# A change to a kernel

A Trainium2 kernel in raw Bass. Each change is traced through the code before it is run; then its result is given, and at the end why.

## The inputs

From the reference program:

~~~python
kernel_name = 'mk_flamingo_gated_d2_seqx_r8_40d270'
~~~

The reference program's inputs, by name, type and shape:

~~~text
x: float32 [8, 128, 512]
ctx_4096: float32 [8, 128, 512]
mask_BxSxS2_bk0: bool [8, 128, 128]
g_xattn: float32 [2]
g_ffn: float32 [2]
L0_xattn_position_bias: float32 [32, 128, 128]
L0_xattn_ln_weight: float32 [512]
L0_xattn_w_q: float32 [4096, 512]
L0_xattn_w_k: float32 [4096, 512]
L0_xattn_w_v: float32 [4096, 512]
L0_xattn_w_out: float32 [512, 4096]
L0_ffn_qweight: int32 [8, 512, 16]
L0_ffn_lut4: float32 [512, 16]
L0_ffn_lut8: float32 [512, 256]
L0_ffn_bias: float32 [512]
L1_xattn_Wq: float32 [512, 4096]
L1_xattn_Wk: float32 [512, 1024]
L1_xattn_Wv: float32 [512, 1024]
L1_xattn_Wo: float32 [4096, 512]
L1_xattn_q_norm_w: float32 [128]
L1_xattn_k_norm_w: float32 [128]
L1_ffn_weight: float16 [512, 512]
L1_ffn_bias: float16 [1, 512]
~~~

## The kernel

This version passes the check below. Parts that the changes do not touch are left out, as marked.

~~~python
import concourse.bass as bass
from concourse import mybir
from contextlib import ExitStack
fp32 = mybir.dt.float32
fp32r = mybir.dt.float32r
fp16 = mybir.dt.float16
bf16 = mybir.dt.bfloat16
i32 = mybir.dt.int32
u8 = mybir.dt.uint8
ALU = mybir.AluOpType
ACT = mybir.ActivationFunctionType
AX = mybir.AxisListType
P = 128
B = 8
D = 512
C = D // P
H = 32
KV = 8
GQ = H // KV
NG = H // 2
U = 64
FIRST_ORDER = (2, 3, 4, 0, 1)
BODY = 8
TL = U // BODY
LO_BITS, HI_BITS = 4, 8
EST_T = 64.0
EPS_LN, EPS_RMS, EPS_QK = 1e-5, 1e-5, 1e-6
NEG = 1e30
W1 = 5 * 1024
def wait(eng, sem, count):
    if not (isinstance(count, int) and count < 1):
        eng.wait_ge(sem, count)
def build(nc, x, ctx_t, mask, gates, w0, bias0, lnw, qweight, lut4, lut8, ffn0_bias, w1, qk_norm, ffn1_w, ffn1_bias, out):
    stack = ExitStack()
    with stack:
# ... lines 36 to 39 left out
        xr = keep("residual", [P, B, D], fp32)
# ... lines 41 to 46 left out
        tg = keep("tg", [P, 4], fp32)
        stats = keep("stats", [P, B, 6], fp32)
        mv = keep("mv", [P, B, 2], fp32)
        ve = keep("ve", [P, 2, B], fp32)
        roots = keep("roots", [P, 2, B], fp32)
        rstd, scale0 = roots[:, 0, :], roots[:, 1, :]
        half = keep("half", [P, B], fp32)
# ... lines 54 to 107 left out
        stage1 = tmp("stage1", [P, 2, 1024], fp32)
# ... lines 109 to 143 left out
        by_chunk = lambda ap: ap.rearrange("p (c n) -> p c n", c=C)
        fw_hi, fw_lo = by_chunk(w1_hi[:, 1, 0:2048]), by_chunk(w1_lo[:, 1, 0:2048])
# ... lines 146 to 151 stand in the diff
            if phase_no < 3:
# ... lines 153 to 159 stand in the diff
        (x_in0, x_in1, x_in2, x_in3, x_in4, x_in5, x_in6, x_in7) = x_in = sems(" ".join(f"x_in{b}" for b in range(B)))
        gate_in, lnw_in, mask_in, quant_in, fbias_in, const_done = sems(
# ... lines 162 to 165 left out
        (ve_done, rstd_done, z_done, xt_ps, xt_hi_done, xt_lo_done) = sems(
            "ve_done rstd_done z_done xt_ps xt_hi_done xt_lo_done")
# ... lines 168 to 172 left out
        (added, max_done, recip_done, rn_done, pt_done, ot_lo_done, acc_done) = sems(
# ... lines 174 to 179 left out
        wlt_ps, fw_hi_done, fw_lo_done, fw_in = sems("wlt_ps fw_hi_done fw_lo_done fw_in")
        fy_ps, facc_done, out_done = sems("fy_ps facc_done out_done")
        w1_in, w1_hi_done, w1_lo_done = (sems(" ".join(f"{n}{w}" for w in range(5))) for n in ("w1_in_", "w1_hi_", "w1_lo_"))
        kv1, q1, tk1, tq1, s1, d1, o1, y1 = sems("kv1 q1 tk1 tq1 s1 d1 o1 y1")
        (ksq1, qc1, qsq1, qh1, kh1, e1, ph1, oh1) = sems("ksq1 qc1 qsq1 qh1 kh1 e1 ph1 oh1")
        (vl1, kms1, ks1, qss1, qms1, ql1, kl1, nm1, nb1s, rn1s, pl1, ol1, acc1) = sems(
# ... lines 186 to 192 left out
        tok = lambda b: slice(b * P, (b + 1) * P)
        by4 = lambda ap: ap.rearrange("p (a n) -> p a n", a=4)
# ... lines 195 to 199 left out
        def _(sp):
            sp.dma_start(tg[:, :], gates.to_broadcast([P, 4])).then_inc(gate_in, 16)
# ... lines 202 to 205 left out
            def load_rows(b):
                sp.dma_start(xr[:, b, :], x[b, :, :]).then_inc(x_in[b], 16)
# ... lines 208 to 246 left out
            def load1(n, piece):
                sp.dma_start(stage1[:, piece % 2, :], w1[n, piece, :, :]).then_inc(w1_in[piece], 16)
            sp.wait_ge(acc_done, U)
# ... lines 250 to 261 left out
            sp.wait_ge(w1_lo_done[4], KV - 1)
            sp.wait_ge(w1_lo_done[3], KV - 1)
            sp.dma_start(stage1[:, :, :].bitcast(fp16)[:, 0, :], ffn1_w).then_inc(fw_in, 16)
            sp.dma_start(fbias16, ffn1_bias.to_broadcast([P, D])).then_inc(fbias_in, 16)
            for b in range(B):
                sp.wait_ge(facc_done, B + b + 1)
                sp.dma_start(out[b, :, :], xr[:, b, :]).then_inc(out_done, 16)
            sp.wait_ge(out_done, 16 * B)
        @block.gpsimd
        def _(pool):
            pool.memset(ident[:, :], 0.0).then_inc(ident_done, 1)
            pool.memset(half[:, :], -0.5).then_inc(half_done, 1)
# ... lines 274 to 276 left out
            pool.iota(shifts[:, :], pattern=[[1, 32]], base=0, channel_multiplier=0).then_inc(const_done, 1)
            def rsqrt(dst, src, exponent, ready, count, done):
# ... lines 279 to 286 stand in the diff
                pool.tensor_tensor(xr[:, b, :], xr[:, b, :], row, ALU.add).then_inc(biased, 1)
            def weighted(b):
                pool.wait_ge(z_scaled, b + 1)
                pool.tensor_tensor(z_rows(0, b), z_rows(0, b), lnw_bc, ALU.mult).then_inc(z0_done, 1)
            pool.wait_ge(half_done, 1)
            pool.wait_ge(lnw_in, 16)
            row_roots(0, 0)
            weighted(0)
            weighted(1)
            row_roots(0, 1)
# ... lines 297 to 302 left out
            def slot(t, j, tail=False):
                i, n, p, parity = BODY * t + j, 2 * t + j // 4, j % 4, (j // 4) % 2
                first = isinstance(t, int) and t == 0
                last = isinstance(t, int) and t == TL - 1
                if not tail:
                    if p == 0:
                        pool.wait_ge(bias_in[parity], 16 * (t + 1))
                    wait(pool, added, i - 1)
                    pool.tensor_tensor(
# ... lines 312 to 314 left out
                        ALU.add).then_inc(bm_done, 1)
                if not (first and j == 0):
                    pool.wait_ge(rn_done, i)
                    pool.tensor_tensor(by4(pr), by4(pr), rn[:, :].unsqueeze(2).to_broadcast([P, 4, P]),
                                       ALU.mult).then_inc(norm_done, 1)
                if first and j == 0:
                    row_roots(0, 3)
                    weighted(6)
                    weighted(7)
                if first and 1 <= j <= B // 2:
                    pool.wait_ge(base_ready, 2)
# ... lines 326 to 331 stand in the diff
                for j in range(BODY):
                    slot(t, j)
            for j in range(BODY):
                slot(TL - 1, j)
            slot(TL - 1, BODY, tail=True)
            def first_low(k):
                piece = FIRST_ORDER[k]
                cols = slice(1024 * piece, 1024 * (piece + 1))
# ... lines 340 to 346 stand in the diff
            add_bias(1, 0, fbias[:, :])
            add_bias(1, 1, fbias[:, :])
            row_roots(1, 2)
            add_bias(1, 2, fbias[:, :])
            add_bias(1, 3, fbias[:, :])
            row_roots(1, 3)
# ... lines 353 to 371 left out
            def slot1(t, j, tail=False):
                i = BODY * t + j
                first = isinstance(t, int) and t == 0
                last = isinstance(t, int) and t == TL - 1
                if not (first and j == 0):
                    pool.wait_ge(rn1s, i)
                    for half_p, done in ((0, pn1a), (2, pn1b)):
                        pool.tensor_tensor(p1[:, half_p:half_p + 2, :], p1[:, half_p:half_p + 2, :],
                                           rn1[:, half_p:half_p + 2].unsqueeze(2).to_broadcast([P, 2, 256]),
                                           ALU.mult).then_inc(done, 1)
# ... lines 382 to 384 left out
                if last and not tail:
# ... lines 386 to 388 left out
                    if j in (3, 5, 7):
                        row_roots(3, (j - 3) // 2)
# ... lines 391 to 393 left out
                for j in range(BODY):
                    slot1(t, j)
# ... lines 396 to 405 stand in the diff
            act.wait_ge(gate_in, 16)
            nc.scalar.activation(tg[:, :], tg[:, :], ACT.Tanh).then_inc(tanh_done, 1)
            def transposed_hi(phase_no, b):
                act.wait_ge(xt_ps, B * phase_no + b + 1)
                nc.scalar.activation(xt_hi[:, :, tok(b)], by4(bank[XT_BANK[phase_no][b]][:, :]),
                                     ACT.Copy).then_inc(xt_hi_done, 1)
# ... lines 412 to 426 left out
            def exponentials(count):
                act.wait_ge(max_done, count)
                wait(act, pt_ps, count - 1)
# ... lines 430 to 433 left out
            def output_hi(count, j):
                act.wait_ge(o_ps, count)
                wait(act, y_ps, count - 2)
                nc.scalar.activation(ot0_hi[:, j % 2, :], OB[:, :], ACT.Copy).then_inc(ot_hi_done, 1)
            def slot(t, j):
                i, n, p, parity = BODY * t + j, 2 * t + j // 4, j % 4, (j // 4) % 2
                first = isinstance(t, int) and t == 0
                last = isinstance(t, int) and t == TL - 1
                if not (first and j == 0):
                    exponentials(i)
                def next_weight():
                    act.wait_ge(w_in[p], 16 * (n + 2))
                    wait(act, (q_ps, k_ps, v_ps, y_ps)[p], 4 * n)
# ... lines 447 to 450 left out
                wait(act, s_ps, i)
# ... lines 452 to 455 left out
                wait(act, o_ps, i - 1)
# ... lines 457 to 473 left out
            def weight_hi(c):
                act.wait_ge(wlt_ps, c + 1)
                nc.scalar.activation(fw_hi[:, c, :], bank[WLT_BANK[c]][:, :], ACT.Copy).then_inc(fw_hi_done, 1)
            def first_rounded(k):
                piece = FIRST_ORDER[k]
                cols = slice(1024 * piece, 1024 * (piece + 1))
# ... lines 480 to 483 left out
            weight_hi(0)
            weight_hi(1)
# ... lines 486 to 497 stand in the diff
                transposed_hi(1, b)
            with act.If(some_high(act)):
                for c in range(C):
                    act.wait_ge(hi_wt, c + 1)
                    nc.scalar.activation(fw8_hi[:, c, :], bank[4 + c][:, :], ACT.Copy).then_inc(hi_fw_hi, 1)
# ... lines 503 to 519 left out
            def exponentials1(count, parity):
                act.wait_ge(nb1s, count)
                wait(act, d1, count - 1)
# ... lines 523 to 526 left out
                last_op.then_inc(e1, 1)
            def probabilities_hi(count):
                act.wait_ge(d1, count)
                wait(act, o1, count - 1)
                for kc in range(2):
                    last_op = nc.scalar.activation(pt_hi[:, kc, :], (T0B, T1B)[kc][:, :], ACT.Copy)
                last_op.then_inc(ph1, 1)
            def output1_hi(count):
                act.wait_ge(o1, count)
                wait(act, y1, count - 1)
                nc.scalar.activation(ot1_hi[:, :], O1B[:, :], ACT.Copy).then_inc(oh1, 1)
            def slot1(t, j):
                i = BODY * t + j
                first = isinstance(t, int) and t == 0
                last = isinstance(t, int) and t == TL - 1
# ... lines 542 to 550 left out
                if not (last and j == BODY - 1):
                    wait(act, o1, i - 2)
                    kv_out(i + 2, (j + 1) % 4)
# ... lines 554 to 559 stand in the diff
                    q_out(i + 2)
                if first and j == 0:
                    transposed_hi(2, 6)
                    transposed_hi(2, 7)
                if not (first and j == 0):
                    output1_hi(i)
                if last and j >= 4:
                    act.wait_ge(fw_in, 16)
                    act.wait_ge(y1, U - BODY)
                    nc.scalar.activation(fw1[:, j - 4, :], by4(stage1[:, :, :].bitcast(fp16)[:, 0, :])[:, j - 4, :],
                                         ACT.Copy).then_inc(fw_hi_done, 1)
            for j in range(BODY):
                slot1(0, j)
            with act.Fori(1, TL - 1) as t:
                for j in range(BODY):
# ... lines 575 to 588 stand in the diff
            steps = [0]
            def link(op):
                steps[0] += 1
# ... lines 592 to 618 stand in the diff
                                        ALU.subtract, ALU.mult).then_inc(done, 1)
            def first_weight_lo(w):
# ... lines 621 to 623 left out
            def context_lo(p):
                pair = slice(2 * p * P, 2 * (p + 1) * P)
                dve.wait_ge(ctx_hi_done, p + 1)
                nc.vector.tensor_tensor(ct_lo[:, :, pair], ctx_raw[p], ct_hi[:, :, pair].bitcast(fp32),
# ... lines 628 to 644 left out
            nc.vector.tensor_scalar(negm[:, :, :], by_batch, NEG, -NEG, ALU.mult, ALU.add).then_inc(negm_done, 1)
# ... lines 646 to 649 left out
            def residual_factors():
                dve.wait_ge(tanh_done, 1)
                dve.wait_ge(rstd_done, 4)
                link(nc.vector.tensor_tensor(base_b[:, :], mv[:, :, 0], rstd[:, :], ALU.mult))
                nc.vector.tensor_scalar(base_s[:, :], rstd[:, :], tg[:, 0:1], 1.0, ALU.mult, ALU.add).then_inc(base_ready, 1)
                link(nc.vector.tensor_scalar(base_b[:, :], base_b[:, :], -1.0, None, ALU.mult))
                nc.vector.tensor_scalar(base_b[:, :], base_b[:, :], tg[:, 0:1], None, ALU.mult).then_inc(base_ready, 1)
# ... lines 657 to 682 left out
            def dequantise(code, c, count):
                wait(dve, wl_done, count - 1)
                nc.vector.tensor_scalar(eq[:, :], idx[:, c, :], codes[:, bass.ds(code, 1)],
                                        lut[:, c, bass.ds(code, 1)], ALU.is_equal, ALU.mult).then_inc(eq_done, 1)
                dve.wait_ge(eq_done, count)
                nc.vector.tensor_tensor(wl[:, c, :], wl[:, c, :], eq[:, :], ALU.add).then_inc(wl_done, 1)
            def maxima(count, parity):
                dve.wait_ge(s_ps, count)
                dve.wait_ge(bm_done, count)
                wait(dve, exp_done, count - 1)
                nc.vector.tensor_tensor(sc, SB[:, :], bm[:, parity, :], ALU.add).then_inc(added, 1)
                dve.wait_ge(added, count)
                nc.vector.tensor_reduce(nmax[:, :], by4(sc), axis=AX.X, op=ALU.max, negate=True).then_inc(max_done, 1)
            def accumulate(count, pair):
# ... lines 697 to 699 left out
                nc.vector.scalar_tensor_tensor(out=xr[:, pair + 1, :], in0=YB[:, :], scalar=tg[:, 0:1],
                                               in1=xr[:, pair + 1, :], op0=ALU.mult, op1=ALU.add).then_inc(acc_done, 1)
            def inverse_sums(count, pair):
# ... lines 703 to 705 left out
                nc.vector.tensor_tensor(by2(rn[:, :]), by2(rn[:, :]),
                                        valid[:, pair:pair + 2].unsqueeze(1).to_broadcast([P, 2, 2]),
                                        ALU.mult).then_inc(rn_done, 1)
            def probabilities_out(count):
                dve.wait_ge(pt_ps, count)
                wait(dve, o_ps, count - 1)
# ... lines 712 to 716 left out
            def slot(t, j):
                i, n, p, parity = BODY * t + j, 2 * t + j // 4, j % 4, (j // 4) % 2
                first = isinstance(t, int) and t == 0
                last = isinstance(t, int) and t == TL - 1
                lag1 = not (first and j < 1)
# ... lines 722 to 728 left out
                if lag1:
                    maxima(i, (j - 1) % 2)
                if not (first and j < 3):
# ... lines 732 to 737 stand in the diff
                    nc.vector.tensor_reduce(valid[:, :], by_batch, axis=AX.X, op=ALU.max).then_inc(valid_done, 1)
                    dve.wait_ge(valid_done, 1)
                if lag1:
                    inverse_sums(i, 2 * ((j - 1) % 4))
                if first and j == 0:
                    row_stats(0, 3)
                    normed_rows(0, 6)
                    normed_rows(0, 7)
                if not (last and j >= 4) and not (first and j == 0):
# ... lines 747 to 780 left out
            def weight_lo(c):
                dve.wait_ge(fw_hi_done, c + 1)
                nc.vector.tensor_tensor(fw_lo[:, c, :], bank[WLT_BANK[c]][:, :], fw_hi[:, c, :].bitcast(fp32),
                                        ALU.subtract).then_inc(fw_lo_done, 1)
            def feed_forward(phase_no, gate, b):
# ... lines 786 to 792 stand in the diff
                link(nc.vector.tensor_tensor(norm_sq[:, part], mv[:, part, 1], rstd[:, part], ALU.mult))
                link(nc.vector.tensor_tensor(norm_sq[:, part], norm_sq[:, part], rstd[:, part], ALU.mult))
                link(nc.vector.tensor_scalar(gate_hi[:, part], norm_sq[:, part], float(D), EST_T ** 2, ALU.mult, ALU.is_gt))
                link(nc.vector.tensor_scalar(gate_lo[:, part], gate_hi[:, part], -1.0, 1.0, ALU.mult, ALU.add))
                if part.stop == B:
                    nc.vector.tensor_reduce(any_hi[:, 0:1], gate_hi[:, :], axis=AX.X, op=ALU.max).then_inc(any_done, 1)
                    dve.wait_ge(any_done, 1)
                    link(nc.vector.tensor_scalar(gate_hi[:, :], gate_hi[:, :], tg[:, 2:3], None, ALU.mult))
                link(nc.vector.tensor_scalar(gate_lo[:, part], gate_lo[:, part], tg[:, 2:3], None, ALU.mult))
            def low_forward(b):
# ... lines 803 to 823 stand in the diff
            dve.wait_ge(acc_done, U - 1)
            row_stats(1, 2)
            token_gates(slice(0, 4))
            accumulate(U, 6)
            dve.wait_ge(acc_done, U)
            row_stats(1, 3)
            transposed_lo(1, 2)
            transposed_lo(1, 3)
            normed_rows(1, 4)
            normed_rows(1, 5)
            low_forward(0)
            token_gates(slice(4, B))
# ... lines 836 to 846 left out
            with dve.If(some_high(dve)):
# ... lines 848 to 854 left out
                dve.wait_ge(facc_done, 4)
# ... lines 856 to 861 left out
                with dve.Fori(0, 2 ** HI_BITS) as code:
                    for c in range(C):
                        dve.wait_ge(hi_add, C * code + c + 1)
                        nc.vector.tensor_scalar(eq8[:, :], idx8[:, c, :], code_now[:, :], lut8_sb[:, c, bass.ds(code, 1)],
                                                ALU.is_equal, ALU.mult).then_inc(hi_eq, 1)
                        dve.wait_ge(hi_eq, C * code + c + 1)
                        nc.vector.tensor_tensor(wl8[:, c, :], wl8[:, c, :], eq8[:, :], ALU.add).then_inc(hi_add, 1)
                    nc.vector.tensor_scalar(code_now[:, :], code_now[:, :], 1.0, None, ALU.add).then_inc(hi_chain, 1)
# ... lines 870 to 874 left out
                for b in range(B):
                    dve.wait_ge(hi_y, b + 1)
                    nc.vector.scalar_tensor_tensor(out=xr[:, b, :], in0=bank[2 + b % 2][:, :], scalar=gate_hi[:, b:b + 1],
                                                   in1=xr[:, b, :], op0=ALU.mult, op1=ALU.add).then_inc(hi_acc, 1)
                dve.wait_ge(hi_acc, B)
            dve.wait_ge(facc_done, 2)
# ... lines 881 to 885 left out
            dve.wait_ge(facc_done, 4)
# ... lines 887 to 893 left out
            dve.wait_ge(facc_done, 6)
            row_stats(2, 2)
            dve.wait_ge(facc_done, B)
            row_stats(2, 3)
            def split_hi(n, piece, parity):
                dve.wait_ge(w1_in[piece], 16 * n)
                cols = slice(1024 * piece, 1024 * (piece + 1))
                nc.vector.tensor_scalar(w1_hi[:, parity, cols], stage1[:, piece % 2, :], 1.0, None,
                                        ALU.mult).then_inc(w1_hi_done[piece], 1)
# ... lines 903 to 907 left out
            def k_mean(count):
                dve.wait_ge(ksq1, count)
                nc.vector.tensor_scalar(k_ms[:, :], k_ss[:, :], 1.0 / P, EPS_QK, ALU.mult, ALU.add).then_inc(kms1, 1)
# ... lines 911 to 920 left out
            def q_mean(count):
                dve.wait_ge(qsq1, count)
                nc.vector.tensor_reduce(q_ss[:, :], by4(q_sq[:, :]), axis=AX.X, op=ALU.add).then_inc(qss1, 1)
                dve.wait_ge(qss1, count)
                nc.vector.tensor_scalar(q_ms[:, :], q_ss[:, :], 1.0, EPS_QK * P, ALU.mult, ALU.add).then_inc(qms1, 1)
# ... lines 926 to 931 left out
            def maxima1(count, parity):
                dve.wait_ge(s1, count)
                wait(dve, e1, count - 1)
                for a in range(2):
                    last_op = nc.vector.tensor_reduce(nmax1[:, 2 * a:2 * a + 2], by2((S0B, S1B)[a][:, :]),
                                                      axis=AX.X, op=ALU.max, negate=True)
                last_op.then_inc(nm1, 1)
                dve.wait_ge(nm1, count)
                dve.wait_ge(qr1, count)
                nc.vector.tensor_tensor(nb1[:, :], nmax1[:, :], q_r[:, parity, :], ALU.mult).then_inc(nb1s, 1)
            def inverse_sums1(count):
                dve.wait_ge(e1, count)
                nc.vector.reciprocal(rn1[:, :], sum1[:, :]).then_inc(rn1s, 1)
            def accumulate1(count, b):
                dve.wait_ge(y1, count)
                nc.vector.scalar_tensor_tensor(out=xr[:, b, :], in0=Y1B[:, :], scalar=tg[:, 1:2], in1=xr[:, b, :],
                                               op0=ALU.mult, op1=ALU.add).then_inc(acc1, 1)
            def probabilities_lo(count):
                dve.wait_ge(ph1, count)
                for kc in range(2):
                    last_op = nc.vector.tensor_tensor(pt_lo[:, kc, :], (T0B, T1B)[kc][:, :],
                                                      pt_hi[:, kc, :].bitcast(fp32), ALU.subtract)
                last_op.then_inc(pl1, 1)
# ... lines 955 to 958 left out
            def slot1(t, j):
                i = BODY * t + j
                first = isinstance(t, int) and t == 0
# ... lines 962 to 968 stand in the diff
                dve.wait_ge(kh1, i + 1)
                nc.vector.scalar_tensor_tensor(out=kt_lo[:, :], in0=KVB[:, 0:256], scalar=kw[:, 0:1],
                                               in1=kt_hi[:, :].bitcast(fp32), op0=ALU.mult,
                                               op1=ALU.subtract).then_inc(kl1, 1)
                if first and j == 0:
                    transposed_lo(2, 2)
                    transposed_lo(2, 3)
# ... lines 976 to 982 stand in the diff
                    split_lo(t + 1, j - 1, (t + 1) % 2)
                if lag1:
# ... lines 985 to 990 stand in the diff
                if last and j == 2:
                    dve.wait_ge(fbias_in, 32)
                    nc.vector.tensor_scalar(fbias1, fbias16, tg[:, 3:4], None, ALU.mult)
                if last and j in (4, 6):
                    normed_rows(3, j - 4)
                    normed_rows(3, j - 3)
# ... lines 997 to 1001 left out
                    transposed_lo(2, 5)
# ... lines 1003 to 1009 stand in the diff
                    q_mean(i + 2)
                if lag1:
# ... lines 1012 to 1014 left out
            with dve.Fori(1, TL - 1) as t:
                for j in range(BODY):
# ... lines 1017 to 1048 stand in the diff
                n = len(terms)
                for c, (l_hi, l_lo, r_hi, r_lo) in enumerate(terms):
                    nc.tensor.matmul(out_ap, l_hi, r_hi, start=(c == 0), stop=False)
                    nc.tensor.matmul(out_ap, l_hi, r_lo, start=False, stop=False)
                    op = nc.tensor.matmul(out_ap, l_lo, r_hi, start=False, stop=(c == n - 1))
                return op
# ... lines 1055 to 1062 stand in the diff
                op.then_inc(xt_ps, 1)
            pe.wait_ge(ident_done, 2)
            def transposed_probabilities(count):
                pe.wait_ge(norm_done, count)
                wait(pe, pt_done, count - 1)
                for a in range(4):
                    op = nc.tensor.transpose(by4(TB[:, :])[:, a, :], by4(pr)[:, a, :], ident[:, :])
                op.then_inc(pt_ps, 1)
            def attention_output(count, parity):
                pe.wait_ge(pt_done, count)
                pe.wait_ge(v_done, count)
                wait(pe, ot_lo_done, count - 1)
# ... lines 1075 to 1080 left out
            def output_projection(count, k, n):
# ... lines 1082 to 1084 left out
                wait(pe, acc_done, count - 1)
# ... lines 1086 to 1092 left out
            def slot(t, j):
# ... lines 1094 to 1096 left out
                def projected(dst, w, xh, xl, done, free):
                    if p == 0:
                        pe.wait_ge(w_lo_done[w], n + 1)
                    if first and p == j:
                        pe.wait_ge(*((xt_lo_done, 2 * j + 2) if w == 0 else (ctx_lo_done, j + 1)))
                    wait(pe, free, i)
# ... lines 1103 to 1108 left out
                def values():
                    if p == 0:
                        pe.wait_ge(w_lo_done[2], n + 1)
                    wait(pe, v_done, i)
# ... lines 1113 to 1126 left out
                else:
# ... lines 1128 to 1132 left out
                    if first and j == 1:
                        pe.wait_ge(xt_lo_done, 6)
# ... lines 1135 to 1137 left out
                if not (first and j < 2):
                    if first and j == 2:
                        pe.wait_ge(xt_lo_done, B)
# ... lines 1141 to 1146 left out
                wait(pe, added, i)
                for h in range(2):
                    for bb in range(2):
                        part = slice(256 * h + P * bb, 256 * h + P * (bb + 1))
# ... lines 1151 to 1159 left out
            def transpose_weight(c):
                if c < 3:
                    pe.wait_ge((qt_done, kt_done, v_done)[c], U)
                else:
                    pe.wait_ge(fw_lo_done, 1)
                for o in range(C):
                    op = nc.tensor.transpose(bank[WLT_BANK[c]][:, tok(o)], wl[:, o, tok(c)], ident[:, :])
                op.then_inc(wlt_ps, 1)
            def ffn(phase_no, b, terms):
                count = B * (phase_no // 2) + b + 1
                pe.wait_ge(xt_lo_done, B * phase_no + b + 1)
                if b >= 2:
# ... lines 1172 to 1178 stand in the diff
                ffn(1, b, [(x_part, w_part, c) for c in range(C)
                           for x_part, w_part in ((xt_hi, fw_hi), (xt_hi, fw_lo), (xt_lo, fw_hi))])
            def last_ffn(b):
                ffn(3, b, [(x_part, fw1, c) for c in range(C) for x_part in (xt_hi, xt_lo)])
# ... lines 1183 to 1199 stand in the diff
            low_ffn(2)
            transpose_rows(1, 6)
            transpose_rows(1, 7)
            low_ffn(3)
            with pe.If(some_high(pe)):
                pe.wait_ge(hi_add, C * 2 ** HI_BITS + 1)
                pe.wait_ge(acc_done, U)
                pe.wait_ge(ot_lo_done, U)
                for c in range(C):
                    for o in range(C):
                        op = nc.tensor.transpose(bank[4 + c][:, tok(o)], wl8[:, o, tok(c)], ident[:, :])
                    op.then_inc(hi_wt, 1)
                pe.wait_ge(hi_fw_lo, C)
                pe.wait_ge(facc_done, 4)
                pe.wait_ge(xt_lo_done, 2 * B)
                for b in range(B):
                    wait(pe, hi_acc, b - 1)
# ... lines 1217 to 1226 left out
            def keys_values(b, parity, count):
                wait(pe, kl1, count - 1)
                wait(pe, vl1, count - 1)
# ... lines 1230 to 1234 left out
            def queries(b, parity, count):
                wait(pe, ql1, count - 1)
# ... lines 1237 to 1241 left out
            pe.wait_ge(xt_lo_done, 2 * B + 1)
# ... lines 1243 to 1246 left out
            def output_projection1(count, par):
                pe.wait_ge(ol1, count)
                wait(pe, acc1, count - 1)
                op = passes(Y1B[:, :], [(ot1_hi[:, tok(h)], ot1_lo[:, tok(h)],
                                         w1_hi[:, par, 3072 + 512 * h:3072 + 512 * (h + 1)],
                                         w1_lo[:, par, 3072 + 512 * h:3072 + 512 * (h + 1)]) for h in range(GQ)])
                op.then_inc(y1, 1)
            def transposed_probabilities1(count):
                wait(pe, pl1, count - 1)
                for half_p, ready in ((0, pn1a), (2, pn1b)):
                    pe.wait_ge(ready, count)
                    for a in range(half_p, half_p + 2):
                        for kc in range(2):
                            op = nc.tensor.transpose(by4((T0B, T1B)[kc][:, :])[:, a, :], p1[:, a, tok(kc)], ident[:, :])
                op.then_inc(d1, 1)
            def attention_output1(count, place):
                pe.wait_ge(pl1, count)
                wait(pe, ol1, count - 1)
# ... lines 1265 to 1267 left out
            def slot1(t, j):
                i = BODY * t + j
                first = isinstance(t, int) and t == 0
                last = isinstance(t, int) and t == TL - 1
# ... lines 1272 to 1280 left out
                for a in range(2):
                    op = nc.tensor.transpose(KVB[:, tok(a)], k_sb[:, a, :], ident[:, :])
                op.then_inc(tk1, 1)
                if not (first and j < 2):
                    output_projection1(i - 1, own if j >= 2 else other)
                if ahead:
# ... lines 1287 to 1289 left out
                    if first:
                        pe.wait_ge(xt_lo_done, 2 * B + j + 2 if j < BODY - 1 else 3 * B)
                    keys_values((j + 1) % B, other if j == BODY - 1 else own, i + 2)
# ... lines 1293 to 1306 stand in the diff
                    pe.wait_ge(facc_done, B)
                pe.wait_ge(ql1, i + 1)
                pe.wait_ge(kl1, i + 1)
                wait(pe, e1, i)
                for a in range(4):
                    op = passes(by2((S0B, S1B)[a // 2][:, :])[:, a % 2, :],
                                [(qt_hi[:, tok(a)], qt_lo[:, tok(a)], kt_hi[:, :], kt_lo[:, :])])
# ... lines 1314 to 1317 left out
                for j in range(BODY):
                    slot1(t, j)
# ... lines 1320 to 1343 stand in the diff
def kernel(**inputs):
    import numpy as np
# ... lines 1346 to 1354 left out
    kv1 = np.concatenate([rows(a["L1_xattn_Wk"], KV), rows(a["L1_xattn_Wv"], KV)], axis=3).reshape(KV, P, 1, 1024)
# ... lines 1356 to 1383 left out
~~~

## The check

Each version is built for the chip and then run in the instruction-level simulator with its race detector on. The run must end, and the outputs must be finite and agree with the reference within bounds. A version can fail by a data race, a semaphore race, a deadlock, NaN or inf, wrong values, a read of memory that it has not written, or a refusal by the build. The simulator fills memory that was never written with NaN and refuses most reads of bytes that still belong to an earlier tile. The race detector takes semaphore waits and drains, with what follows from them, as order. Queue order serves between TensorE's matmuls and transposes, except in the row-tile case below; on another engine it does not order a compute instruction's write after an earlier compute instruction's read, whatever the distance. It also counts as data races, when nothing orders them, two engines on one PSUM bank and 32-partition quadrant, reads included; two matmuls from different row tiles of one tiling mode into one bank and quadrant; and two Pool instructions in which different Q7 cores both read or both write the same 16 partitions, the cores being counted from each operand's start partition. A wait on an engine's compute instruction covers its earlier compute instructions. Most reads of SBUF or PSUM bytes last written under another tensor's name are refused, padding included.

## Change 1, to the kernel above

~~~diff
--- before.py
+++ after.py
@@ -146,6 +146,8 @@
         fw8_hi, fw8_lo = by_chunk(w1_hi[:, 1, 2048:4096]), by_chunk(w1_lo[:, 1, 2048:4096])
         fw1 = by_chunk(w1_hi[:, 0, 0:2048])
         fbias1 = plain1[:, 4096:4096 + D]
+        pairs = tuple(slice(b, b + 2) for b in range(0, B, 2))
+        PARTS = (pairs, pairs, pairs, pairs[:3] + (slice(6, 7), slice(7, 8)))
         def z_rows(phase_no, b):
             if phase_no == 0:
                 return z0[b % 3]
@@ -153,7 +155,8 @@
                 return z_mid[:, b % 4, :]
             return plain1[:, D * b:D * (b + 1)]
         WLT_BANK = (0, 1, 2, 0)
-        XT_BANK = [(3, 4, 6, 7, 4, 5, 6, 7), (0, 1) * 4, (4, 5, 6, 7) * 2, (0, 1) * 4]
+        XT_BANK = ((3, 4, 6, 7, 4, 5, 6, 7), (3, 1, 0, 1, 0, 1, 0, 1), (4, 5, 6, 7) * 2, (0, 0, 1, 0, 1, 0, 1, 0))
+        FFN_BANK = {1: (2, 3) * 4, 3: (1, 2, 3, 2, 3, 2, 3, 2)}
         bank = [stack.enter_context(nc.psum_tensor(f"bank{n}", [P, 512], fp32)) for n in range(8)]
         QB, KB, VB, SB, TB, OB, YA, YB = bank
         KVB, Q1B, S0B, S1B, T0B, T1B, O1B, Y1B = bank
@@ -279,8 +282,9 @@
                 pool.wait_ge(ready, count)
                 pool.tensor_tensor(dst, src, exponent, ALU.pow).then_inc(done, 1)
             def row_roots(phase_no, p):
-                both, pair = (2 if phase_no == 0 else 1), slice(2 * p, 2 * p + 2)
-                rsqrt(roots[:, 0:both, pair], ve[:, 0:both, pair], half[:, 0:2 * both].rearrange("p (a n) -> p a n", a=both),
+                both, tiles = (2 if phase_no == 0 else 1), PARTS[phase_no][p]
+                n = both * (tiles.stop - tiles.start)
+                rsqrt(roots[:, 0:both, tiles], ve[:, 0:both, tiles], half[:, 0:n].rearrange("p (a n) -> p a n", a=both),
                       ve_done, 4 * phase_no + p + 1, rstd_done)
             def add_bias(phase_no, b, row):
                 pool.wait_ge(z_done, B * (phase_no - 1) + b + 1)
@@ -326,6 +330,8 @@
                     for b in (2 * j - 2, 2 * j - 1):
                         pool.tensor_scalar(xr[:, b, :], xr[:, b, :], base_s[:, b:b + 1], base_b[:, b:b + 1],
                                            ALU.mult, ALU.add).then_inc(base_done, 1)
+                if last and not tail and j == BODY - 1:
+                    row_roots(1, 0)
             for j in range(BODY):
                 slot(0, j)
             with pool.Fori(1, TL - 1) as t:
@@ -340,7 +346,6 @@
                 pool.wait_ge(first_hi, k + 1)
                 pool.tensor_tensor(w1_lo[:, 0, cols], plain1[:, cols], w1_hi[:, 0, cols].bitcast(fp32),
                                    ALU.subtract).then_inc(first_lo, 1)
-            row_roots(1, 0)
             first_low(0)
             first_low(1)
             row_roots(1, 1)
@@ -396,10 +401,11 @@
             for j in range(BODY):
                 slot1(TL - 1, j)
             slot1(TL - 1, BODY, tail=True)
+            row_roots(3, 3)
             add_bias(3, 4, fbias1)
             add_bias(3, 5, fbias1)
-            row_roots(3, 3)
             add_bias(3, 6, fbias1)
+            row_roots(3, 4)
             add_bias(3, 7, fbias1)
         @block.scalar
         def _(act):
@@ -486,12 +492,12 @@
             exponentials(U)
             weight_hi(2)
             weight_hi(3)
+            transposed_hi(1, 0)
+            transposed_hi(1, 1)
             first_rounded(0)
             first_rounded(1)
             output_hi(U, BODY - 1)
             first_rounded(2)
-            transposed_hi(1, 0)
-            transposed_hi(1, 1)
             first_rounded(3)
             first_rounded(4)
             for b in range(2, B):
@@ -554,6 +560,8 @@
                 if first and j == 0:
                     transposed_hi(2, 4)
                     transposed_hi(2, 5)
+                if last and j == BODY - 1:
+                    transposed_hi(3, 0)
                 if not (first and j == 0):
                     probabilities_hi(i)
                 if not (last and j == BODY - 1):
@@ -575,14 +583,14 @@
                     slot1(t, j)
             for j in range(BODY):
                 slot1(TL - 1, j)
+            transposed_hi(3, 1)
             exponentials1(U, (BODY - 1) % 2)
-            transposed_hi(3, 0)
-            transposed_hi(3, 1)
-            probabilities_hi(U)
             transposed_hi(3, 2)
             transposed_hi(3, 3)
+            probabilities_hi(U)
+            transposed_hi(3, 4)
             output1_hi(U)
-            for b in range(4, B):
+            for b in range(5, B):
                 transposed_hi(3, b)
         @block.vector
         def _(dve):
@@ -592,27 +600,28 @@
                 op.then_inc(chain, 1)
                 dve.wait_ge(chain, steps[0])
             def row_stats(phase_no, p):
-                pair = slice(2 * p, 2 * p + 2)
-                for b in (2 * p, 2 * p + 1):
+                tiles = PARTS[phase_no][p]
+                for b in range(tiles.start, tiles.stop):
                     if phase_no == 0:
                         dve.wait_ge(x_in[b], 16)
                     last_op = nc.vector.bn_stats(stats[:, b, :], xr[:, b, :])
                 link(last_op)
-                for b in (2 * p, 2 * p + 1):
+                for b in range(tiles.start, tiles.stop):
                     last_op = nc.vector.bn_aggr(mv[:, b, :], stats[:, b, :])
                 link(last_op)
-                op = nc.vector.tensor_scalar(ve[:, 0, pair], mv[:, pair, 1], EPS_LN, None, ALU.add)
+                op = nc.vector.tensor_scalar(ve[:, 0, tiles], mv[:, tiles, 1], EPS_LN, None, ALU.add)
                 if phase_no == 0:
                     link(op)
-                    op = nc.vector.scalar_tensor_tensor(out=ve[:, 1, pair], in0=ve[:, 0, pair], scalar=EPS_RMS,
-                                                        in1=mv[:, pair, 1], op0=ALU.mult, op1=ALU.add)
+                    op = nc.vector.scalar_tensor_tensor(out=ve[:, 1, tiles], in0=ve[:, 0, tiles], scalar=EPS_RMS,
+                                                        in1=mv[:, tiles, 1], op0=ALU.mult, op1=ALU.add)
                 op.then_inc(ve_done, 1)
             def transposed_lo(phase_no, b):
                 dve.wait_ge(xt_hi_done, B * phase_no + b + 1)
                 nc.vector.tensor_tensor(xt_lo[:, :, tok(b)], by4(bank[XT_BANK[phase_no][b]][:, :]),
                                         xt_hi[:, :, tok(b)].bitcast(fp32), ALU.subtract).then_inc(xt_lo_done, 1)
             def normed_rows(phase_no, b):
-                dve.wait_ge(rstd_done, 4 * phase_no + b // 2 + 1)
+                part = [tiles.start <= b < tiles.stop for tiles in PARTS[phase_no]].index(True)
+                dve.wait_ge(rstd_done, 4 * phase_no + part + 1)
                 wait(dve, xt_ps, B * phase_no + b + 1 - {0: 3, 3: B}.get(phase_no, 4))
                 scale, done = (scale0, z_scaled) if phase_no == 0 else (rstd, z_done)
                 nc.vector.tensor_scalar(z_rows(phase_no, b), xr[:, b, :], mv[:, b, 0:1], scale[:, b:b + 1],
@@ -732,6 +741,9 @@
                     if first and j < 3 + B // 2:
                         dve.wait_ge(base_done, 2 * (j - 3) + 2)
                     accumulate(i - 2, 2 * ((j - 3) % 4))
+                if last and j == BODY - 1:
+                    dve.wait_ge(acc_done, U - 3)
+                    row_stats(1, 0)
                 if first and j == 1:
                     transposed_lo(0, 4)
                     transposed_lo(0, 5)
@@ -786,7 +798,7 @@
                 count = B * (phase_no // 2) + b + 1
                 dve.wait_ge(fy_ps, count)
                 dve.wait_ge(biased, count)
-                nc.vector.scalar_tensor_tensor(out=xr[:, b, :], in0=bank[2 + b % 2][:, :], scalar=gate, in1=xr[:, b, :],
+                nc.vector.scalar_tensor_tensor(out=xr[:, b, :], in0=bank[FFN_BANK[phase_no][b]][:, :], scalar=gate, in1=xr[:, b, :],
                                                op0=ALU.mult, op1=ALU.add).then_inc(facc_done, 1)
             def token_gates(part):
                 dve.wait_ge(rstd_done, 4 + part.stop // 2)
@@ -803,21 +815,19 @@
                 feed_forward(1, gate_lo[:, b:b + 1], b)
             maxima(U, (BODY - 1) % 2)
             weight_lo(0)
+            normed_rows(1, 0)
+            normed_rows(1, 1)
             weight_lo(1)
             inverse_sums(U, B - 2)
-            dve.wait_ge(acc_done, U - 3)
-            row_stats(1, 0)
+            weight_lo(2)
             probabilities_out(U)
+            transposed_lo(1, 0)
+            weight_lo(3)
             accumulate(U - 2, 2)
-            normed_rows(1, 0)
-            normed_rows(1, 1)
-            weight_lo(2)
-            weight_lo(3)
             output_lo(U, (BODY - 1) % 2)
             dve.wait_ge(acc_done, U - 2)
             row_stats(1, 1)
             accumulate(U - 1, 4)
-            transposed_lo(1, 0)
             transposed_lo(1, 1)
             normed_rows(1, 2)
             normed_rows(1, 3)
@@ -962,7 +972,7 @@
                 last = isinstance(t, int) and t == TL - 1
                 lag1 = not (first and j < 1)
                 ahead = not (last and j == BODY - 1)
-                if lag1 and not (first and j == 1):
+                if lag1:
                     maxima1(i, (j - 1) % 2)
                 dve.wait_ge(qh1, i + 1)
                 nc.vector.tensor_tensor(qt_lo[:, :], Q1B[:, :], qt_hi[:, :].bitcast(fp32), ALU.subtract).then_inc(ql1, 1)
@@ -976,7 +986,6 @@
                     normed_rows(2, 6)
                     normed_rows(2, 7)
                 if first and j == 1:
-                    maxima1(i, 0)
                     transposed_lo(2, 6)
                     transposed_lo(2, 7)
                 if not last and 1 <= j < 6:
@@ -985,6 +994,9 @@
                     inverse_sums1(i)
                 if not (first and j < 2):
                     accumulate1(i - 1, (j - 2) % B)
+                if last and j == BODY - 1:
+                    transposed_lo(3, 0)
+                    probabilities_lo(i)
                 if last and j in (3, 5, 7):
                     dve.wait_ge(acc1, i - 1)
                     row_stats(3, (j - 3) // 2)
@@ -1003,7 +1015,7 @@
                 if not last and j < 5:
                     wait(dve, y1 if j >= 3 else q1, 8 * t)
                     split_hi(t + 1, j, (t + 1) % 2)
-                if lag1:
+                if lag1 and not (last and j == BODY - 1):
                     probabilities_lo(i)
                 if ahead:
                     k_scaled(i + 2)
@@ -1017,32 +1029,36 @@
                     slot1(t, j)
             for j in range(BODY):
                 slot1(TL - 1, j)
+            last_gate = tg[:, 3:4]
             maxima1(U, (BODY - 1) % 2)
-            transposed_lo(3, 0)
+            feed_forward(3, last_gate, 0)
             transposed_lo(3, 1)
-            inverse_sums1(U)
             normed_rows(3, 4)
             normed_rows(3, 5)
+            inverse_sums1(U)
             accumulate1(U - 1, 6)
+            dve.wait_ge(acc1, U - 1)
+            row_stats(3, 3)
+            transposed_lo(3, 2)
+            transposed_lo(3, 3)
+            normed_rows(3, 6)
             probabilities_lo(U)
-            transposed_lo(3, 2)
-            feed_forward(3, tg[:, 3:4], 0)
-            transposed_lo(3, 3)
-            feed_forward(3, tg[:, 3:4], 1)
+            feed_forward(3, last_gate, 1)
             output1_lo(U)
+            transposed_lo(3, 4)
+            feed_forward(3, last_gate, 2)
+            feed_forward(3, last_gate, 3)
+            transposed_lo(3, 5)
             accumulate1(U, 7)
             dve.wait_ge(acc1, U)
-            row_stats(3, 3)
-            transposed_lo(3, 4)
-            feed_forward(3, tg[:, 3:4], 2)
-            transposed_lo(3, 5)
-            normed_rows(3, 6)
+            row_stats(3, 4)
+            transposed_lo(3, 6)
             normed_rows(3, 7)
-            feed_forward(3, tg[:, 3:4], 3)
-            transposed_lo(3, 6)
+            feed_forward(3, last_gate, 4)
+            feed_forward(3, last_gate, 5)
             transposed_lo(3, 7)
-            for b in range(4, B):
-                feed_forward(3, tg[:, 3:4], b)
+            feed_forward(3, last_gate, 6)
+            feed_forward(3, last_gate, 7)
         @block.tensor
         def _(pe):
             def passes(out_ap, terms):
@@ -1055,8 +1071,10 @@
             def transpose_rows(phase_no, b):
                 count = B * phase_no + b + 1
                 pe.wait_ge(*((z0_done, count) if phase_no == 0 else (z_done, count - B)))
-                if phase_no in (1, 3) or b >= 4:
-                    pe.wait_ge(xt_lo_done, count - (4 if phase_no in (0, 2) else 2))
+                if phase_no in (0, 2):
+                    wait(pe, xt_lo_done, count - 4 if b >= 4 else 0)
+                elif b >= 3 or (phase_no, b) == (3, 1):
+                    pe.wait_ge(xt_lo_done, count - (1 if b == 1 else 2))
                 place = z_rows(phase_no, b)
                 for c in range(C):
                     op = nc.tensor.transpose(bank[XT_BANK[phase_no][b]][:, tok(c)], place[:, tok(c)], ident[:, :])
@@ -1172,7 +1190,7 @@
                     pe.wait_ge(facc_done, count - 2)
                 n = len(terms)
                 for k, (x_part, w_part, c) in enumerate(terms):
-                    op = nc.tensor.matmul(bank[2 + b % 2][:, :], x_part[:, c, tok(b)], w_part[:, c, :],
+                    op = nc.tensor.matmul(bank[FFN_BANK[phase_no][b]][:, :], x_part[:, c, tok(b)], w_part[:, c, :],
                                           start=(k == 0), stop=(k == n - 1))
                 op.then_inc(fy_ps, 1)
             def low_ffn(b):
@@ -1183,17 +1201,18 @@
             pe.wait_ge(wl_done, C * 2 ** LO_BITS)
             for c in range(C):
                 transpose_weight(c)
+            pe.wait_ge(added, U)
+            transpose_rows(1, 0)
+            pe.wait_ge(fw_lo_done, 2)
+            transpose_rows(1, 1)
             transposed_probabilities(U)
             attention_output(U, (BODY - 1) % 2)
             output_projection(U - 1, BODY - 2, NG - 1)
             pe.wait_ge(fw_lo_done, C)
-            transpose_rows(1, 0)
-            transpose_rows(1, 1)
+            low_ffn(0)
             output_projection(U, BODY - 1, NG - 1)
             transpose_rows(1, 2)
             transpose_rows(1, 3)
-            pe.wait_ge(added, U)
-            low_ffn(0)
             low_ffn(1)
             transpose_rows(1, 4)
             transpose_rows(1, 5)
@@ -1293,14 +1312,23 @@
                 if first and j == 0:
                     transpose_rows(2, 4)
                     transpose_rows(2, 5)
+                if last and j == BODY - 1:
+                    pe.wait_ge(kl1, U)
+                    transpose_rows(3, 0)
                 if not (first and j < 1):
                     if first and j == 1:
                         pe.wait_ge(xt_lo_done, 3 * B)
                     transposed_probabilities1(i)
                 if ahead:
                     queries((j + 1) % B, other if j == BODY - 1 else own, i + 2)
+                if last and j == BODY - 1:
+                    pe.wait_ge(fw_hi_done, 2 * C)
+                    pe.wait_ge(ql1, U)
+                    last_ffn(0)
                 if not (first and j < 1):
                     attention_output1(i, (j - 1) % 4)
+                if last and j == BODY - 1:
+                    transpose_rows(3, 1)
                 if first and j == 0:
                     transpose_rows(2, 6)
                     transpose_rows(2, 7)
@@ -1320,24 +1348,21 @@
             for j in range(BODY):
                 slot1(TL - 1, j)
             output_projection1(U - 1, (KV - 1) % 2)
-            transpose_rows(3, 0)
-            transpose_rows(3, 1)
-            pe.wait_ge(fw_hi_done, 2 * C)
-            pe.wait_ge(e1, U)
-            last_ffn(0)
-            transposed_probabilities1(U)
-            last_ffn(1)
+            pe.wait_ge(facc_done, B + 1)
             transpose_rows(3, 2)
             transpose_rows(3, 3)
+            pe.wait_ge(e1, U)
+            last_ffn(1)
+            transposed_probabilities1(U)
+            last_ffn(2)
+            transpose_rows(3, 4)
             attention_output1(U, (BODY - 1) % 4)
-            last_ffn(2)
-            output_projection1(U, (KV - 1) % 2)
-            transpose_rows(3, 4)
             last_ffn(3)
             transpose_rows(3, 5)
+            output_projection1(U, (KV - 1) % 2)
+            transpose_rows(3, 6)
             last_ffn(4)
             last_ffn(5)
-            transpose_rows(3, 6)
             transpose_rows(3, 7)
             last_ffn(6)
             last_ffn(7)
~~~

### Trace

**Step 1. Inventory, in diff order.**
- `PARTS`: statistics groups. Phase 3 has five, the last two of one row each.
- `XT_BANK` phase 1 becomes (3,1,0,1,…) and phase 3 (0,0,1,0,1,…). `FFN_BANK[3]` is (1,2,3,2,3,2,3,2).
- Pool `row_roots`: slices from `PARTS`; `roots`, `ve`, `half`, `rstd_done`.
- Pool `row_roots(1, 0)` moves into the last slot, j = 7. Its tail gets `row_roots(3, 3)` and `(3, 4)`.
- ACT: `transposed_hi(1, 0..1)` go ahead of `first_rounded(0)`; `transposed_hi(3, 0)` goes into the last `slot1`, j = 7; the tail is reordered.
- DVE: `row_stats`, `normed_rows` by `PARTS`; `row_stats(1, 0)` in the last slot; `FFN_BANK` in `feed_forward`; phase 1 order; `maxima1` order in slot 1; `transposed_lo(3, 0)` and `probabilities_lo(63)` earlier; phase 3 tail.
- PE: new `xt_lo_done` waits; `transpose_rows(1, 0..1)` and `low_ffn(0)` earlier; in the last `slot1`, `transpose_rows(3, 0)`, `last_ffn(0)` and `transpose_rows(3, 1)`; tail reordered.

**Step 2. Do the group counts agree with the semaphores?** `ve_done` and `rstd_done` reach 4 per phase for phases 0 to 2, so `4 * phase_no + p + 1` gives 13 to 17 in phase 3. Row 6 finds part 3 and waits for 16; row 7 waits for 17. `token_gates` only uses 6 and 8. For a single row, `half[:, 0:1]` becomes [P,1,1], matching `roots[:, 0:1, 6:7]`. `half` is filled by the memset over all its columns. The counts hold.

**Step 3. Is `row_stats(1, 0)` early enough and safe?** In the last slot i = 63, DVE issues `accumulate(61, 0)` and then waits `acc_done` ≥ 61. Unit 61 is the last for rows 0 and 1. That wait also covers older DVE reads of `mv`. Pool does the normalisation of 63 (needs `rn_done` 63, which DVE issues in the same slot), then waits `ve_done` 5. Neither engine holds up the other.

**Step 4. Phase 1 banks.** Row 0 goes to bank 3, which is SB; `pe.wait_ge(added, U)` stands before it, and the add is SB's printed reader. Row 1 goes to bank 1, last read by `weight_lo(1)`; `pe.wait_ge(fw_lo_done, 2)` closes that. Row 2 goes to bank 0 after `fw_lo_done` ≥ 4. Row 3 waits `xt_lo_done` 12−2 = 10, and row 4 waits 11, so alternate banks are free. `low_ffn(1)` writes bank 3 after `xt_lo_done` ≥ 10, past row 0's read at 9.

**Step 5. Can phase 1's new order stall?** PE's row 0 needs `z_done` 1 from `normed_rows(1, 0)`, which needs `rstd_done` 5, given in step 3. PE's row 1 needs `weight_lo(1)`, whose ACT half precedes `exponentials(U)`. ACT then needs `xt_ps` 9 and 10, both issued by PE ahead of `transposed_probabilities(U)`. DVE's `inverse_sums(U)` needs `exp_done` from ACT and comes before `probabilities_out(U)`. `output_projection(63)` needs `acc_done` 62, given by `accumulate(U - 2, 2)`, which waits on a projection already issued. `low_ffn(0)` needs `xt_lo_done` 9, before that accumulate. The chain advances. Where `z_mid` lies is in a left-out line, so aliasing there is not judged.

**Step 6. `maxima1(1, 0)` at the head of slot 1.** It needs `s1` 1. PE's scores of slot 0 follow `transpose_rows(2, 6)` and `(2, 7)`, which wait `xt_lo_done` 19 and 20; DVE issues those in slot 0. Nothing printed makes PE's slot 0 need DVE's slot 1. No stall.

**Step 7. PE in the last `slot1`, t = 7, j = 7, i = 63.** The order is:
1. the transposes of K, then `output_projection1(62, own)`;
2. `pe.wait_ge(kl1, U)` and `transpose_rows(3, 0)`;
3. `transposed_probabilities1(63)`;
4. `pe.wait_ge(fw_hi_done, 2 * C)`, `pe.wait_ge(ql1, U)`, `last_ffn(0)`;
5. `attention_output1(63, 2)`;
6. `transpose_rows(3, 1)`, then the scores.

Item 2: `kl1` 64 comes from DVE in this slot before `accumulate1(62, 5)`, and only needs ACT's `kh1` 64. Bank 0's K columns are then free. It passes.

**Step 8. Who brings `fw_hi_done` to 8?** C = 4. `weight_hi(0..3)` give 4. The other four come from ACT's `slot1`, under `if last and j >= 4:`, one each at j = 4, 5, 6, 7. `first_low` waits on another semaphore, `first_hi`, and the high branch increments `hi_fw_hi`. So the eighth increment is the copy into `fw1[:, 3, :]` at j = 7.

**Step 9. What stands before that copy on ACT?** The printed order at j = 7 is `transposed_hi(3, 0)`, `probabilities_hi(63)`, then `output1_hi(i)` with i = 63, then the `fw1` copy. `output1_hi` begins `act.wait_ge(o1, count)`, so `o1` ≥ 63. The Trainium skill (the PSUM page) states that the ScalarE queue is strict FIFO, so the copy cannot overtake this wait.

**Step 10. Who gives `o1` 63?** `attention_output1(i, …)` runs once per slot from i = 1. Slot 1 gives 1, slot 8 (t = 1, j = 0) gives 8, and slot 62 gives 62. The increment line is left out, but this is the per-unit producer of the count that ACT consumes as unit numbers. Number 63 is item 5 of step 7, behind PE's wait for `fw_hi_done` ≥ 8. PE holds at 7 waiting for ACT's copy; ACT holds at `o1` = 62 waiting for PE's item 5. Before the change the wait for `2 * C` stood after all slots, behind `attention_output1(63)`. No hunk moves the ACT copy ahead of `output1_hi`.

**Step 11. Could PE's reordering let item 5 through?** The Trainium skill allows TensorE only to pull weight loads ahead, with matmuls in program order, and the semaphore wait is in program order. The cycle stands on every schedule.

**Step 12. Remaining places, briefly.** Phase 3 row 1 uses bank 0 after `xt_lo_done` 26−1 = 25, which covers `transposed_lo(3, 0)`. `last_ffn(0)` writes bank 1, the Q1B bank, behind `ql1` U. Row 2 goes to bank 1 behind `facc_done` 9, the read of `last_ffn(0)`'s result. `last_ffn(1)` takes bank 2 behind `e1` U. Row 3, bank 0, waits 26. These hold as orderings but are never reached past the cycle.

**Step 13. Weighing.** No race was found in the printed lines ahead of the last `slot1`. The one fault is the cycle `fw_hi_done` 8 → ACT `output1_hi(63)` → `o1` 63 → PE behind `fw_hi_done` 8, independent of timing. The forecast is that the run stops in the last slot of the second attention, with PE and ACT waiting on each other and `out` never stored.

Verdict before the run: it deadlocks (chance of passing: 3 in 100).

### Result

The version deadlocked.

~~~text
DeadlockException: Deadlock detected!
simulate(): machine quiescent with 14 timeline(s) still parked — deadlock:
  Core 0: ACT waits for PE, PE waits for ACT.
  The program has branches, so an instruction said to be still to come may never run.
  Core 0: ACT is stuck at I-1934 (EventSemaphore, just before kernel.py:543): o1 (Sem205) is 62 and must be >= 63. PE I-9724 (Matmult, kernel.py:1069) would add 1, but comes 15 instructions after I-9708, where PE is stuck; 1 more instruction would add to it.
  Core 0: PE is stuck at I-9708 (EventSemaphore, just before kernel.py:1193): fw_hi_done (S
~~~

## Why change 1 failed

Another version passed the same check. Against the failing version:

~~~diff
--- before.py
+++ after.py
@@ -571,10 +571,10 @@
                     transposed_hi(2, 7)
                 if not (first and j == 0):
                     output1_hi(i)
-                if last and j >= 4:
+                if last and 3 <= j < 3 + C:
                     act.wait_ge(fw_in, 16)
                     act.wait_ge(y1, U - BODY)
-                    nc.scalar.activation(fw1[:, j - 4, :], by4(stage1[:, :, :].bitcast(fp16)[:, 0, :])[:, j - 4, :],
+                    nc.scalar.activation(fw1[:, j - 3, :], by4(stage1[:, :, :].bitcast(fp16)[:, 0, :])[:, j - 3, :],
                                          ACT.Copy).then_inc(fw_hi_done, 1)
             for j in range(BODY):
                 slot1(0, j)
~~~

In the last `slot1` (t = 7, j = 7, i = 63), PE meets the added `pe.wait_ge(fw_hi_done, 2 * C)`, which needs 8. `weight_hi` gives four. The other four come from ACT's `if last and j >= 4:`, one each at j = 4 to 7. The eighth stands behind `output1_hi(63)`, whose `act.wait_ge(o1, count)` needs 63. That increment belongs to `attention_output1(i, (j - 1) % 4)`, which PE issues only after the wait and `last_ffn(0)`. ACT therefore stops with `o1` at 62 and PE stops at 7 of 8. The message names both parties; its PE value is cut off, so the 7 is counted from the code.

The original kernel has the same ACT copies. It was protected because its wait stood after all slots, behind `attention_output1(63)`.

The repair's `3 <= j < 3 + C` with index `j - 3` makes the copies at j = 3 to 6. The eighth then follows `output1_hi(62)`, whose `o1` 62 comes from PE's slot 62, before the wait. `act.wait_ge(y1, U - BODY)` still guards the buffer. This is a cure.

The rule, that in-order streams waiting on each other never advance, comes from the code and message. The hang page of the Trainium skill lists an unsatisfiable set of waits as a hang cause, so a chip would hang too (not run).

The trace in hindsight. The forecast was right. Steps 8 to 10 decided it: the eighth increment at j = 7, behind `o1` 63, behind PE's wait; the message confirms `o1` at 62 and PE stuck ahead of the adding Matmult.

Step 7 is loose: "only needs ACT's `kh1` 64". DVE must first pass `maxima1(63, …)`, which waits for `s1` 63, and `dve.wait_ge(qh1, i + 1)`, `qh1` 64. This changes nothing, since PE got past that wait.

Step 10 took `o1`'s increment from a left-out line; the message supports it. Step 5 left `z_mid` aliasing open and step 12 checked the later tail. The passing repair, which leaves those lines alone, settles both for the simulator, not for the chip.

To carry over. When a wait for a total count moves into a loop slot on one engine, find the slot and position of the last increment, and check whether the incrementing engine must first pass a wait that this engine satisfies only later in the same slot.
